# A change to a kernel

A Trainium2 kernel in raw Bass. Each change is traced through the code before it is run; then its result is given, and at the end why.

## The inputs

The reference program's inputs, by name, type and shape:

~~~text
x: float32 [16, 256, 512]
ctx_2048: float32 [16, 256, 512]
g_xattn: float32 [1]
g_ffn: float32 [1]
L0_xattn_ssm_kernel: float32 [32, 512]
L0_xattn_D: float32 [32]
L0_ffn_gate_up_packed: int32 [2816, 64]
L0_ffn_gate_up_scales: float16 [4, 2816]
L0_ffn_down_packed: int32 [512, 176]
L0_ffn_down_scales: float16 [11, 512]
~~~

## The kernel

This version passes the check below. Parts that the changes do not touch are left out, as marked.

~~~python
from contextlib import ExitStack
import concourse.bass as bass
from concourse import mybir
F32 = mybir.dt.float32
F16 = mybir.dt.float16
I32 = mybir.dt.int32
ALU = mybir.AluOpType
ACT = mybir.ActivationFunctionType
AX_X = mybir.AxisListType.X
AX_XY = mybir.AxisListType.XY
RMAX = bass.bass_isa.ReduceOp.max
P = 128
BATCH, CHANNELS, L = 16, 256, 512
HD = 8
HEADS = CHANNELS // HD
LB = L // P
QUAD = 4
ROWS = QUAD * P
INNER = 1408
IC = INNER // P
GU = 2 * IC
HALF = HD * 8
EXT = HALF + 32
PAIRS = 4 * HALF + 32
SLOTS_Z = 5
LN_EPS = 1e-5
RMS_EPS = 1e-6
TB = 2
DB = IC // 2 + 1
SIZES = [2, 2] + [QUAD] * ((HEADS - QUAD) // QUAD)
GROUPS = len(SIZES)
FIRST_HEAD = [sum(SIZES[:g]) for g in range(GROUPS + 1)]
GROUP_OF = [g for g in range(GROUPS) for _ in range(SIZES[g])]
X1_SLOTS = 9
BANKS = 3
TILE_TICKS = 4
STEP_TICKS = 3
TILES = GROUPS * GU
GROUP_TICKS = GU * TILE_TICKS
STEPS = {TILE_TICKS * at + 1 + STEP_TICKS * k: (at // GU, at % GU, k) for at in range(TILES) for k in range(LB)}
SCALED = {}
for _tick in sorted(STEPS):
    if STEPS[_tick][2] < LB - 1:
        SCALED[STEPS[_tick]] = len(SCALED) + 1
TICKS = {}
def place(tick, stage, *what):
    TICKS.setdefault(int(tick), []).append((stage,) + what)
for _at in range(GROUPS * IC):
# ... lines 49 to 52 left out
HEAD_TICKS = GROUP_TICKS // QUAD
WINDOWS = [None, None, 0, 34] + [GROUP_TICKS * (2 + n // QUAD) - 10 - (QUAD - n % QUAD) * HEAD_TICKS
                                 for n in range(HEADS - QUAD)]
WINDOWS.append(WINDOWS[-1] + HEAD_TICKS)
WINDOW = [(0, "add_attention", -1), (0, "load_taps", 1), (0, "conv", 0, 0, 0), (1, "weigh", 0, 0), (3, "sum", 0, 0), (2, "scale_c", 1),
          (3, "norm_scalars", -1), (4, "normalise", -1), (4, "conv", 0, 1, 0), (5, "conv", 0, 1, 1), (6, "weigh", 0, 1), (7, "sum", 0, 1),
          (6, "turn_c", 1), (1, "load_c", 2), (7, "take_c", 1), (7, "turn_x", -1), (8, "pairs", 1, 0), (8, "x_high", -1),
          (8, "conv", 0, 2, 0), (9, "conv", 0, 2, 1), (9, "x_low", -1), (10, "conv", 0, 2, 2), (10, "pairs", 1, 1),
          (11, "weigh", 0, 2), (12, "sum", 0, 2), (11, "high", 1, 0), (11, "make_q", 1), (12, "low", 1, 0), (13, "high", 1, 1),
          (2, "load_x", 2), (14, "conv", 0, 3, 0), (15, "turn_q", 1), (15, "conv", 0, 3, 1), (16, "take_q", 1),
          (15, "stats", 2), (15, "low", 1, 1), (16, "conv", 0, 3, 2), (17, "conv", 0, 3, 3), (18, "weigh", 0, 3), (19, "sum", 0, 3),
          (18, "scalars", 2), (21, "turn_out", 0)]
for _n in range(2, HEADS + 1):
    _wide = WINDOWS[_n + 1] - WINDOWS[_n] if _n < HEADS else HEAD_TICKS
    for _at, _stage, _shift, *_rest in WINDOW:
        _own = _n + _shift
        if _own < HEADS and (_shift >= 0 or _n > 2):
            place(WINDOWS[_n] + _at * _wide // HEAD_TICKS, _stage, _own, *_rest)
DOWN_CHUNKS = [0, 1, 2, 3, 5, 6, 7, 7, 10, 11, 11]
SQUARE_AT, MEAN_AT, FINISH_AT = 12, 13, 16
def place_down(tick, head, chunks, square, mean, finish):
    for c in range(IC):
        place(tick + chunks[c], "down", head, c)
    place(tick + square, "square_y", head)
    place(tick + mean, "y_scalars", head)
    place(tick + finish, "finish", head)
for _n in range(HEADS - QUAD):
    _g = GROUP_OF[_n]
    _i = _n - FIRST_HEAD[_g] + (0 if _g > 1 else 2 - _g)
    place_down(GROUP_TICKS * (_g + 1) + 8 + HEAD_TICKS * _i, _n, DOWN_CHUNKS, SQUARE_AT, MEAN_AT, FINISH_AT)
for _i in range(QUAD):
    place_down(GROUP_TICKS * GROUPS + 8 + IC * _i, HEADS - QUAD + _i, range(IC), IC, IC + 1, IC + 2)
LAST_TICK = max(TICKS) + 1
GATE_BATCHES = [(0, 2), (2, 2), (4, 2), (6, 2), (8, 2), (10, 1)]
DOWN_BATCHES = [(0, 2), (2, 2), (4, 2)]
MAX_COLS = 2 * 2 * P
GATE_AT = {4: 3, 13: 4, 22: 5}
DOWN_AT = {60: 0, 84: 1, 110: 2}
for _tick, _batch in GATE_AT.items():
    place(_tick, "unpack_gate", _batch)
for _tick, _batch in DOWN_AT.items():
    place(_tick, "unpack_down", _batch)
place(28, "split_scales")
place(32, "store_scales")
place(40, "spread_scales")
DOWN_STEPS = 2 * len(DOWN_BATCHES) + 4
def gate_words(batch):
    first, count = GATE_BATCHES[batch]
    return LB * first * 2 * P // 4, LB * count * 2 * P // 4
def columns(g):
    first = FIRST_HEAD[g] % QUAD
    return slice(first * P, (first + SIZES[g]) * P)
def wait(eng, sem, count):
    if not isinstance(count, int) or count > 0:
        eng.wait_ge(sem, count)
def flamingo_block(nc, x, ctx, g_xattn, g_ffn, taps, skip, gu_packed, gu_scales, dn_packed, dn_scales,
                   identity, out):
    with ExitStack() as es:
        def sb(name, shape, dt):
            return es.enter_context(nc.sbuf_tensor(name, shape, dt))
        def ps(name, shape, dt=F32):
            return es.enter_context(nc.psum_tensor(name, shape, dt))
        def sem(name):
            return es.enter_context(nc.semaphore(name))
        toeplitz = nc.dram_tensor("toeplitz_taps", [HEADS, 2, P + L], F16, kind="Internal").ap()
        tap_scale = nc.dram_tensor("tap_scale", [HEADS + QUAD, 1], F32, kind="Internal").ap()
        dn_rows = nc.dram_tensor("dn_rows", [2, IC, L], F16, kind="Internal").ap()
        w_gu = sb("w_gu", [P, LB, 2 * INNER], F16)
        w_dn = sb("w_dn", [P, 2, IC, L], F16)
        ident = sb("ident", [P, P], F32)
        x_in = sb("x_in", [P, 4, L], F32)
# ... lines 124 to 132 left out
        o_cols = sb("o_cols", [P, 2, LB, P], F32)
# ... lines 134 to 136 left out
        x1 = sb("x1", [P, X1_SLOTS, L], F32)
# ... lines 138 to 156 left out
        GW = LB * 2 * INNER // 4
        DW = DB * L // 4
        VW = LB * MAX_COLS // 4
        DN = TB * L // 4
# ... lines 161 to 173 left out
        odd_low = h_odd[:, 0:2 * GW].rearrange("p (c s) -> p c s", c=IC)
        def h_at(g, part, c, rows):
            if g < 2:
                return (first_h, second_h)[g][:, part, c, rows]
            if g % 2 == 0:
                return h_even[:, part, c, rows]
            return (odd_high, odd_low)[part][:, c, rows]
        PEAK, CPOW, CREC, MEAN, VAR, VE, RS, QS, QB, RF, MEAN2, VAR2, VE2, RS2, QB2, NEG, NEG2 = range(17)
        (MINUS_HALF, TANH_X, TANH_F, MAX_W, MAX_D, PEAK_W, PEAK_D, POW_W, POW_D, REC_W, REC_D, NORM_W, NORM_D,
         SPARE, H_S, INV, INV2, EPS3) = range(18)
        def col(n):
            return const[:, n:n + 1]
        sums = ps("gate_up", [P, BANKS, ROWS])
        y_sum = ps("y_sum", [P, L])
        conv_banks = [ps("conv", [P, 2, 512]), sums[:, 0:2]]
        def conv_home(head, n):
            return conv_banks[n % 2 if head < 2 else 0]
        def tile_bank(g, tile):
            return sums[:, (g * GU + tile) % BANKS, columns(g)]
        def y_home(head):
            spared = head - (HEADS - QUAD)
            return sums[:, spared - 1, :] if spared > 0 else y_sum[:, :]
        turn_a = ps("turn_a", [P, 512])
# ... lines 197 to 206 left out
        z_zeroed = sem("z_zeroed")
        zeroed, k_step, w_small, tanh_done = sem("zeroed"), sem("k_step"), sem("w_small"), sem("tanh_done")
        bits_done, w_scaled, scales_split, rows_stored = (
            sem("bits_done"), sem("w_scaled"), sem("scales_split"), sem("rows_stored"))
        step_ready, step_done, step_scaled = sem("step_ready"), sem("step_done"), sem("step_scaled")
        dn_spread = sem("dn_spread")
        c_peak, x_moments, c_clamped, x_aggr, c_pow, var_ready, c_recip = (
            sem("c_peak"), sem("x_moments"), sem("c_clamped"), sem("x_aggr"), sem("c_pow"), sem("var_ready"),
            sem("c_recip"))
        rs_ready, q_scale, q_affine, row_factor = sem("rs_ready"), sem("q_scale"), sem("q_affine"), sem("row_factor")
        c_rows_ready, q_rows_ready, c_turned, q_turned = (
            sem("c_rows_ready"), sem("q_rows_ready"), sem("c_turned"), sem("q_turned"))
        c_cols_ready, q_cols_ready, pairs_ready, pairs_hi, pairs_lo = (
            sem("c_cols_ready"), sem("q_cols_ready"), sem("pairs_ready"), sem("pairs_hi"), sem("pairs_lo"))
        conv_done, z_filled, o_ready = sem("conv_done"), sem("z_filled"), sem("o_ready")
        out_turned, x1_ready, x1_moments, x1_aggr, var2_ready, rs2_ready, xn_affine = (
            sem("out_turned"), sem("x1_ready"), sem("x1_moments"), sem("x1_aggr"), sem("var2_ready"),
            sem("rs2_ready"), sem("xn_affine"))
        xn_rows_ready, xn_turned, xn_hi, xn_lo = (
            sem("xn_rows_ready"), sem("xn_turned"), sem("xn_hi"), sem("xn_lo"))
        gate_done, up_done, silu_done, h_ready, h_hi, h_lo = (
            sem("gate_done"), sem("up_done"), sem("silu_done"), sem("h_ready"), sem("h_hi"), sem("h_lo"))
        y_done, squared, mean_square, y_rs, y_scale, out_ready = (
            sem("y_done"), sem("squared"), sem("mean_square"), sem("y_rs"), sem("y_scale"), sem("out_ready"))
        def small(head, c, n=1):
            return head_small[:, head % 4, c:c + n]
        def spread(ap, step, count):
            a = [list(pair) for pair in ap.ap]
            return bass.AP(tensor=ap.tensor, offset=ap.offset, ap=[a[0], a[1], [step, count], a[2]])
        block = es.enter_context(nc.Block())
        def rows_of(tensor, head, half):
            return tensor[8 * half:8 * half + 8, head * HD:head * HD + HD, :].rearrange("b i l -> i b l")
        def load_x(eng, head):
            wait(eng, x1_ready, head - 3)
            for half in range(2):
                eng.dma_start(x_in[64 * half:64 * half + 64, head % 4, :],
                              rows_of(x, head, half)).then_inc(x_loaded[head % 4], 16)
        @block.sync
        def _(sp):
            def load_c(head):
                wait(sp, c_turned, head - 1)
                for half in range(2):
                    sp.dma_start(c_in[64 * half:64 * half + 64, head % 2, :],
                                 rows_of(ctx, head, half)).then_inc(c_loaded[head % 2], 16)
            def load_taps(head):
                wait(sp, conv_done, (head - 1) * LB)
                first = toeplitz[head:head + 1, 0, 1:1 + L]
                windows = bass.AP(tensor=first.tensor, offset=first.offset, ap=[[1, P], [P + L, 2], [1, L]])
                sp.dma_start(t_in[:, head % 2, :, :], windows).then_inc(t_loaded[head % 2], 16)
            def load_factors():
                first = tap_scale[0:HEADS, 0:1]
                everywhere = bass.AP(tensor=first.tensor, offset=first.offset, ap=[[0, P], [1, HEADS]])
                sp.dma_start(tap_factor[:, :], everywhere).then_inc(factor_loaded, 16)
            def store(head):
                sp.wait_ge(out_ready, head + 1)
                for half in range(2):
                    sp.dma_start(rows_of(out, head, half),
                                 x1[64 * half:64 * half + 64, head % X1_SLOTS, :]).then_inc(stored[head % X1_SLOTS], 16)
            def store_scales():
                sp.wait_ge(scales_split, 5)
                sp.dma_start(dn_rows.rearrange("a g o -> a (g o)").rearrange("a (p c) -> p a c", p=P),
                             scale16[:, :, :]).then_inc(rows_stored, 16)
            def spread_scales():
                sp.wait_ge(rows_stored, 16)
                for part in range(2):
                    for half in range(2):
                        row = dn_rows[part:part + 1, half, :]
                        everywhere = bass.AP(tensor=row.tensor, offset=row.offset,
                                             ap=[[0, P // 2], [2 * L, DB - 1], [1, L]])
                        sp.dma_start(dn_scale[64 * half:64 * half + 64, part, 0:DB - 1, :],
                                     everywhere).then_inc(dn_spread, 16)
                row = dn_rows[0:1, IC - 1, :]
                everywhere = bass.AP(tensor=row.tensor, offset=row.offset, ap=[[0, P], [IC * L, 2], [1, L]])
                sp.dma_start(dn_scale[:, :, DB - 1, :], everywhere).then_inc(dn_spread, 16)
# ... lines 281 to 302 left out
            for tick in range(LAST_TICK):
                for stage, *what in TICKS.get(tick, []):
# ... lines 305 to 314 left out
                    elif stage == "spread_scales":
                        spread_scales()
            for n in range(X1_SLOTS):
                sp.wait_ge(stored[n], 32 * len(range(n, HEADS, X1_SLOTS)))
        @block.tensor
        def _(pe):
            turned = {"c": 0, "q": 0, "out": 0, "x": 0}
            def turn(bank, src, done):
                for b in range(LB):
                    mm = pe.transpose(bank[:, P * b:P * b + P], src[:, b], ident[:, :])
                mm.then_inc(done, 1)
            def turn_c(head):
                wait(pe, c_cols_ready, turned["c"] * 2)
                wait(pe, x1_ready, turned["out"])
                pe.wait_ge(c_rows_ready, head + 1)
                turn(turn_a, c_in[:, head % 2, :].rearrange("p (b t) -> p b t", b=LB), c_turned)
                turned["c"] += 1
            def turn_q(head):
                wait(pe, q_cols_ready, turned["q"] * 2)
                wait(pe, xn_lo, turned["x"])
                pe.wait_ge(q_rows_ready, head + 1)
                turn(turn_b, q_rows[:, :].rearrange("p (b t) -> p b t", b=LB), q_turned)
                turned["q"] += 1
            def turn_out(head):
                wait(pe, c_cols_ready, turned["c"] * 2)
                wait(pe, x1_ready, turned["out"])
                pe.wait_ge(o_ready, (head + 1) * LB)
                turn(turn_a, o_cols[:, head % 2], out_turned)
                turned["out"] += 1
            def turn_x(head):
                wait(pe, q_cols_ready, turned["q"] * 2)
                wait(pe, xn_lo, turned["x"])
                pe.wait_ge(xn_rows_ready, head + 1)
                turn(turn_b, xn_rows[:, :].rearrange("p (b t) -> p b t", b=LB), xn_turned)
                turned["x"] += 1
            def conv(head, n, b):
                if b == 0:
                    wait(pe, z_filled, (head * LB + n - (head < 2)) * 3)
                    if n == 0:
                        pe.wait_ge(t_loaded[head % 2], (head // 2 + 1) * 16)
                    if n % 2 == 0:
                        pe.wait_ge(pairs_lo, head * 2 + n // 2 + 1)
                for part, moving in ((0, (pair_hi, pair_lo)), (1, (pair_hi,))):
                    w = t_in[:, head % 2, part, (n - b) * P:(n - b + 1) * P]
                    for m in moving:
                        for half in range(2):
                            mm = pe.matmul(conv_home(head, n)[:, half, 0:PAIRS], w, m[:, head % 2, 2 * b + half, :],
                                           start=(b == 0 and part == 0 and m is pair_hi),
                                           stop=(b == n and part == 1))
                if b == n:
                    mm.then_inc(conv_done, 1)
            def gate_up_step(g, tile, k):
                at = g * GU + tile
                if k > 0:
                    pe.wait_ge(step_scaled, SCALED[g, tile, k - 1])
                else:
# ... lines 371 to 375 left out
                    if at >= BANKS:
                        pe.wait_ge(h_ready if (at - BANKS) % 2 else silu_done, (at - BANKS) // 2 + 1)
                bank = tile_bank(g, tile)
                w = w_gu[:, k, tile * P:(tile + 1) * P]
# ... lines 380 to 383 left out
                if k < LB - 1:
                    mm.then_inc(step_done, 1)
                elif tile % 2:
                    mm.then_inc(up_done, 1)
                else:
                    mm.then_inc(gate_done, 1)
            def down(head, c):
                g = GROUP_OF[head]
                s = head - FIRST_HEAD[g]
                if c == 0:
                    if head == 0:
                        pe.wait_ge(w_scaled, len(GATE_BATCHES) + DOWN_STEPS)
                    if head <= HEADS - QUAD:
                        wait(pe, out_ready, head)
                    elif head == HEADS - QUAD + 1:
                        pe.wait_ge(silu_done, GROUPS * IC)
                        pe.wait_ge(h_ready, GROUPS * IC)
                if s == 0:
                    pe.wait_ge(h_lo, g * IC + c + 1)
                bank = y_home(head)
                rows = slice(s * P, s * P + P)
                pe.matmul(bank, h_at(g, 0, c, rows), w_dn[:, 0, c, :], start=(c == 0), stop=False)
                pe.matmul(bank, h_at(g, 0, c, rows), w_dn[:, 1, c, :], start=False, stop=False)
                mm = pe.matmul(bank, h_at(g, 1, c, rows), w_dn[:, 0, c, :], start=False, stop=(c == IC - 1))
                if c == IC - 1:
                    mm.then_inc(y_done, 1)
            pe.wait_ge(ident_in, 16)
            turn_c(0)
            turn_q(0)
            turn_c(1)
            for n in range(3):
                for b in range(n + 1):
                    conv(0, n, b)
            turn_q(1)
            for b in range(LB):
                conv(0, 3, b)
            pe.wait_ge(q_cols_ready, 4)
            pe.wait_ge(w_small, 2)
            pe.transpose(turn_b[0:32, 0:P], peaks_at[:, :], ident[:, :]).then_inc(peaks_turned, 1)
            turn_out(0)
            conv(1, 0, 0)
            pe.wait_ge(peaks_wide, 2)
            pe.transpose(turn_b[:, P:P + 32], peaks_row[:, 0:P], ident[0:32, 0:32]).then_inc(peaks_turned, 1)
            conv(1, 1, 0)
            conv(1, 1, 1)
            pe.wait_ge(w_small, 3)
            turn_x(0)
            for b in range(3):
                conv(1, 2, b)
            turn_c(2)
            for b in range(LB):
                conv(1, 3, b)
            turn_q(2)
            turn_out(1)
            turn_x(1)
            for tick in range(LAST_TICK):
                step = STEPS.get(tick)
                if step:
                    gate_up_step(*step)
                for stage, *what in TICKS.get(tick, []):
                    if stage == "conv":
                        conv(*what)
                    elif stage == "turn_c":
                        turn_c(*what)
                    elif stage == "turn_q":
                        turn_q(*what)
                    elif stage == "turn_out":
                        turn_out(*what)
                    elif stage == "turn_x":
                        turn_x(*what)
                    elif stage == "down":
                        down(*what)
        @block.scalar
        def _(act):
            def scale_c(head):
                act.wait_ge(c_recip, head + 1)
                act.activation(c_in[:, head % 2, :], c_in[:, head % 2, :], ACT.Copy,
                               scale=small(head, CREC)).then_inc(c_rows_ready, 1)
            def make_q(head):
                wait(act, q_turned, head)
                act.wait_ge(q_affine, head + 1)
                act.activation(q_rows[:, :], x_in[:, head % 4, :], ACT.Identity, scale=small(head, QS),
                               bias=small(head, QB)).then_inc(q_rows_ready, 1)
            def extend(dst, bank, done, scale):
                src = bank[:, :].rearrange("p (g c) -> p g c", c=HALF)
                act.activation(dst[:, :, 0:HALF], src, ACT.Copy, scale=scale).then_inc(done, 1)
                act.activation(dst[:, :, HALF:EXT], src[:, :, 0:EXT - HALF], ACT.Copy, scale=scale).then_inc(done, 1)
            def take_c(head):
                wait(act, pairs_ready, head * 4)
                act.wait_ge(c_turned, head + 1)
                extend(c_cols, turn_a, c_cols_ready, 32.0)
            def take_q(head):
                wait(act, z_filled, (head - 1) * LB * 3)
                act.wait_ge(q_turned, head + 1)
                extend(q_cols[:, head % 2], turn_b, q_cols_ready, 1.0)
            def pairs_high(head, n):
                if n == 0:
                    wait(act, conv_done, (head - 1) * LB)
                act.wait_ge(pairs_ready, head * 4 + 2 * n + 2)
                act.activation(pair_hi[:, head % 2, 4 * n:4 * n + 4, :], pair32[:, 4 * n:4 * n + 4, :],
                               ACT.Copy).then_inc(pairs_hi, 1)
            def normalise(head):
                wait(act, xn_turned, head)
                act.wait_ge(xn_affine, head + 1)
                act.activation(xn_rows[:, :].rearrange("p (t k m) -> p t k m", t=LB, k=2),
                               x1[:, head % X1_SLOTS, :].rearrange("p (t m k) -> p t k m", t=LB, k=2),
                               ACT.Identity, scale=small(head, RS2),
                               bias=small(head, QB2)).then_inc(xn_rows_ready, 1)
            def x_high(head):
                act.wait_ge(xn_turned, head + 1)
                at = head % QUAD * P
                act.activation(xn_cols[:, GROUP_OF[head] % 2, 0, :, at:at + P],
                               turn_b[:, :].rearrange("p (b r) -> p b r", b=LB), ACT.Copy).then_inc(xn_hi, 1)
            def silu(g, u):
                pair = g * IC + u
                if pair >= 2:
                    act.wait_ge(h_lo, pair - 1)
                act.wait_ge(gate_done, pair + 1)
                act.activation(silu_g[:, pair % 2, columns(g)], tile_bank(g, 2 * u), ACT.Silu,
                               scale=step_scale[:, LB - 1, u:u + 1]).then_inc(silu_done, 1)
            def rescale(g, tile, k):
                u, up = tile // 2, tile % 2
                if g == 0 and tile == 0 and k == 0:
                    act.wait_ge(step_ready, 6)
                act.wait_ge(step_done, SCALED[g, tile, k])
                bank = tile_bank(g, tile)
                act.activation(bank, bank, ACT.Copy,
                               scale=step_scale[:, k, up * IC + u:up * IC + u + 1]).then_inc(step_scaled, 1)
            def h_high(g, u):
                pair = g * IC + u
                if u == 0 and g >= 2:
                    act.wait_ge(y_done, FIRST_HEAD[g - 1])
                act.wait_ge(h_ready, pair + 1)
                act.activation(h_at(g, 0, u, slice(0, SIZES[g] * P)), silu_g[:, pair % 2, columns(g)],
                               ACT.Copy).then_inc(h_hi, 1)
            def square_y(head):
                wait(act, squared, head * 2)
                wait(act, mean_square, head - 1)
                act.wait_ge(y_done, head + 1)
                act.activation(square[:, :], y_home(head), ACT.Square,
                               scale=L ** -0.5, accum_out=tile_small[:, head % 2, 0:1]).then_inc(squared, 2)
            load_x(act, 0)
            act.dma_start(ident[:, :], identity).then_inc(ident_in, 16)
            act.dma_start(gate_scales[:, :, :], gu_scales).then_inc(scales_in, 16)
            act.dma_start(scales[:, :], dn_scales).then_inc(scales_in, 16)
            head_words = gate_words(0)[1]
            act.dma_start(packed_gu[:, 0:head_words], gu_packed[:, 0:head_words]).then_inc(gu_loaded[0], 16)
            scale_c(0)
            take_c(0)
            make_q(0)
            take_q(0)
            scale_c(1)
            pairs_high(0, 0)
            pairs_high(0, 1)
            take_c(1)
            act.dma_start(packed_gu[:, head_words:GW], gu_packed[:, head_words:GW]).then_inc(gu_loaded[1], 16)
            act.dma_start(packed_dn, dn_packed).then_inc(dn_loaded, 16)
            act.wait_ge(small_in, 32)
            act.activation(col(TANH_X), col(TANH_X), ACT.Tanh).then_inc(tanh_done, 1)
            act.activation(col(TANH_F), col(TANH_F), ACT.Tanh).then_inc(tanh_done, 1)
            make_q(1)
            take_q(1)
            pairs_high(1, 0)
            pairs_high(1, 1)
            normalise(0)
            x_high(0)
            scale_c(2)
            make_q(2)
            take_c(2)
            take_q(2)
            pairs_high(2, 0)
            pairs_high(2, 1)
            normalise(1)
            x_high(1)
            for tick in range(LAST_TICK):
                step = STEPS.get(tick)
                if step:
                    g, tile, k = step
                    if k < LB - 1:
                        rescale(g, tile, k)
                    elif tile % 2 == 0:
                        silu(g, tile // 2)
                for stage, *what in TICKS.get(tick, []):
                    if stage == "scale_c":
                        scale_c(*what)
                    elif stage == "make_q":
                        make_q(*what)
                    elif stage == "take_c":
                        take_c(*what)
                    elif stage == "take_q":
                        take_q(*what)
                    elif stage == "high":
                        pairs_high(*what)
                    elif stage == "normalise":
                        normalise(*what)
                    elif stage == "x_high":
                        x_high(*what)
                    elif stage == "square_y":
# ... lines 582 to 585 left out
        def _(pool):
            def pairs(head, n):
                if n == 0:
                    wait(pool, pairs_hi, head * 2)
                    wait(pool, pairs_lo, head * 2)
                    pool.wait_ge(c_cols_ready, head * 2 + 2)
                g = slice(4 * n, 4 * n + 4)
                first = c_cols[:, g, 0:HALF]
                pool.tensor_tensor(pair32[:, g, 0:4 * HALF].rearrange("p g (d c) -> p g d c", d=4),
                                   spread(first, 0, 4), spread(first, 8, 4), ALU.mult).then_inc(pairs_ready, 1)
                pool.tensor_tensor(pair32[:, g, 4 * HALF:PAIRS], c_cols[:, g, 0:32], c_cols[:, g, 32:64],
                                   ALU.mult).then_inc(pairs_ready, 1)
            def pairs_low(head, n):
                pool.wait_ge(pairs_hi, head * 2 + n + 1)
                g = slice(4 * n, 4 * n + 4)
                pool.tensor_tensor(pair_lo[:, head % 2, g, :], pair32[:, g, :], pair_hi[:, head % 2, g, :],
                                   ALU.subtract).then_inc(pairs_lo, 1)
            def q_scalars(head):
                pool.wait_ge(var_ready, 2 * head + 2)
                pool.tensor_tensor(small(head, RS), small(head, VE), col(MINUS_HALF), ALU.pow).then_inc(rs_ready, 1)
                pool.wait_ge(c_recip, head + 1)
                pool.wait_ge(rs_ready, head + 1)
                pool.tensor_tensor(small(head, QS), small(head, RS), small(head, CPOW), ALU.mult).then_inc(q_scale, 1)
                pool.wait_ge(q_scale, head + 1)
                pool.tensor_tensor(small(head, QB), small(head, NEG), small(head, QS), ALU.mult).then_inc(q_affine, 1)
            def attention_factor(head):
                if head == 0:
                    pool.wait_ge(factor_loaded, 16)
                pool.wait_ge(c_recip, head + 1)
                pool.tensor_tensor(small(head, RF), small(head, CPOW), tap_factor[:, head:head + 1],
                                   ALU.mult).then_inc(row_factor, 1)
            def norm_scalars(head):
                pool.wait_ge(var2_ready, 2 * head + 2)
                pool.tensor_tensor(small(head, RS2), small(head, VE2), col(MINUS_HALF), ALU.pow).then_inc(rs2_ready, 1)
                pool.wait_ge(rs2_ready, head + 1)
                pool.tensor_tensor(small(head, QB2), small(head, NEG2), small(head, RS2), ALU.mult).then_inc(xn_affine, 1)
            def h_low(g, u):
                pair = g * IC + u
                pool.wait_ge(h_hi, pair + 1)
                rows = slice(0, SIZES[g] * P)
                pool.tensor_tensor(h_at(g, 1, u, rows), silu_g[:, pair % 2, columns(g)], h_at(g, 0, u, rows),
                                   ALU.subtract).then_inc(h_lo, 1)
            def y_scalars(head):
                pool.wait_ge(squared, 2 * head + 2)
                pool.tensor_tensor(tile_small[:, head % 2, 1:2], tile_small[:, head % 2, 0:1], col(EPS3),
                                   ALU.add).then_inc(mean_square, 1)
                pool.wait_ge(mean_square, head + 1)
                pool.tensor_tensor(tile_small[:, head % 2, 2:3], tile_small[:, head % 2, 1:2], col(MINUS_HALF),
                                   ALU.pow).then_inc(y_rs, 1)
                wait(pool, out_ready, head - 1)
                pool.wait_ge(y_rs, head + 1)
                pool.tensor_tensor(tile_small[:, head % 2, 3:4], tile_small[:, head % 2, 2:3], col(TANH_F),
                                   ALU.mult).then_inc(y_scale, 1)
# ... lines 639 to 678 left out
        def _(dve):
            def stats(head):
                n = head
                dve.wait_ge(c_loaded[head % 2], (head // 2 + 1) * 32)
                dve.tensor_reduce(small(head, PEAK), c_in[:, head % 2, :], AX_X, ALU.max,
                                  apply_absolute_value=True).then_inc(c_peak, 1)
                dve.wait_ge(x_loaded[head % 4], (head // 4 + 1) * 32)
                dve.bn_stats(bn[:, 0, :], x_in[:, head % 4, :]).then_inc(x_moments, 1)
                dve.wait_ge(x_moments, n + 1)
                dve.wait_ge(c_peak, n + 1)
                dve.tensor_scalar(small(head, PEAK), small(head, PEAK), 2.0 ** -60, None, ALU.max).then_inc(c_clamped, 1)
                dve.bn_aggr(small(head, MEAN, 2), bn[:, 0, :]).then_inc(x_aggr, 1)
                dve.wait_ge(c_clamped, n + 1)
                dve.tensor_scalar(small(head, CPOW).bitcast(I32), small(head, PEAK).bitcast(I32), 0x7F800000, None,
                                  ALU.bitwise_and).then_inc(c_pow, 1)
                dve.wait_ge(x_aggr, n + 1)
                dve.tensor_scalar(small(head, NEG), small(head, MEAN), -1.0, None, ALU.mult).then_inc(var_ready, 1)
                dve.tensor_scalar(small(head, VE), small(head, VAR), LN_EPS, 1024.0, ALU.add, ALU.mult).then_inc(var_ready, 1)
                dve.wait_ge(c_pow, n + 1)
                dve.reciprocal(small(head, CREC), small(head, CPOW)).then_inc(c_recip, 1)
            def weigh(head, n):
                m = head * LB + n
                if n == 0:
                    dve.wait_ge(q_cols_ready, head * 2 + 2)
                wait(dve, o_ready, m - 1)
                dve.wait_ge(conv_done, m + 1)
                conv_bank = conv_home(head, n)
                y = conv_bank[:, :, 0:HALF]
                ql = q_cols[:, head % 2, 2 * n:2 * n + 2, 0:HALF]
                first, second = z[:, n % 2, :, :, 0], z[:, n % 2, :, :, 1]
                dve.tensor_tensor(spread(first[:, :, 0:HALF], 2 * (HALF + 8), 4), spread(y, HALF, 4), spread(ql, 0, 4),
                                  ALU.mult).then_inc(z_filled, 1)
                dve.tensor_tensor(spread(second[:, :, 0:HALF], 2 * HALF, 3),
                                  spread(conv_bank[:, :, HALF:2 * HALF], HALF, 3),
                                  spread(q_cols[:, head % 2, 2 * n:2 * n + 2, 8:8 + HALF], 8, 3),
                                  ALU.mult).then_inc(z_filled, 1)
                dve.tensor_tensor(spread(second[:, :, 3 * HALF:3 * HALF + 32], 2 * 32, 2),
                                  spread(conv_bank[:, :, 4 * HALF:PAIRS], 0, 2),
                                  spread(q_cols[:, head % 2, 2 * n:2 * n + 2, 32:64], 32, 2),
                                  ALU.mult).then_inc(z_filled, 1)
            def sum_terms(head, n):
                m = head * LB + n
                if n == 0:
                    wait(dve, out_turned, head - 1)
                dve.wait_ge(z_filled, 3 * m + 3)
                dve.tensor_reduce(o_cols[:, head % 2, n, :].rearrange("p (g c) -> p g c", g=2),
                                  z[:, n % 2].rearrange("p g (s c) w -> p g c s w", s=SLOTS_Z), AX_XY,
                                  ALU.add).then_inc(o_ready, 1)
            def add_attention(head):
                n = head
                wait(dve, stored[head % X1_SLOTS], head // X1_SLOTS * 32)
                dve.wait_ge(row_factor, n + 1)
                dve.wait_ge(out_turned, n + 1)
                dve.scalar_tensor_tensor(x1[:, head % X1_SLOTS, :], turn_a[:, :], small(head, RF), x_in[:, head % 4, :],
                                         ALU.mult, ALU.add).then_inc(x1_ready, 1)
                dve.wait_ge(x1_ready, n + 1)
                dve.bn_stats(bn[:, 1, :], x1[:, head % X1_SLOTS, :]).then_inc(x1_moments, 1)
                dve.wait_ge(x1_moments, n + 1)
                dve.tensor_copy(small(head, VE2), small(head, VE2))
                dve.bn_aggr(small(head, MEAN2, 2), bn[:, 1, :]).then_inc(x1_aggr, 1)
                dve.wait_ge(x1_aggr, n + 1)
                dve.tensor_scalar(small(head, NEG2), small(head, MEAN2), -1.0, None, ALU.mult).then_inc(var2_ready, 1)
                dve.tensor_scalar(small(head, VE2), small(head, VAR2), LN_EPS, 2.0 ** -16, ALU.add,
                                  ALU.mult).then_inc(var2_ready, 1)
            def x_low(head):
                dve.wait_ge(xn_hi, head + 1)
                at, parity = head % QUAD * P, GROUP_OF[head] % 2
                dve.tensor_tensor(xn_cols[:, parity, 1, :, at:at + P],
                                  turn_b[:, :].rearrange("p (b r) -> p b r", b=LB),
                                  xn_cols[:, parity, 0, :, at:at + P], ALU.subtract).then_inc(xn_lo, 1)
            def make_h(g, u):
                pair = g * IC + u
                dve.wait_ge(up_done, pair + 1)
                dve.wait_ge(silu_done, pair + 1)
                rows = silu_g[:, pair % 2, columns(g)]
                dve.scalar_tensor_tensor(rows, tile_bank(g, 2 * u + 1), step_scale[:, LB - 1, IC + u:IC + u + 1], rows,
                                         ALU.mult, ALU.mult).then_inc(h_ready, 1)
            def finish(head):
                dve.wait_ge(y_scale, head + 1)
                rows = x1[:, head % X1_SLOTS, :]
                dve.scalar_tensor_tensor(rows, y_home(head), tile_small[:, head % 2, 3:4], rows, ALU.mult,
                                         ALU.add).then_inc(out_ready, 1)
# ... lines 761 to 789 left out
            def gate_weights(batch):
                first, count = GATE_BATCHES[batch]
                at, n = gate_words(batch)
                dve.wait_ge(gu_loaded[batch > 0], 16)
                if batch > 0:
                    dve.wait_ge(w_scaled, batch)
                words, size, sign = packed_gu[:, at:at + n], sizes[0][:, 0:n], signs[0][:, 0:n]
                dve.tensor_scalar(words[64:P], words[64:P], 4, None, ALU.logical_shift_right).then_inc(bits_done, 1)
                dve.wait_ge(bits_done, bits[0] + 1)
                dve.tensor_scalar(size, words, 0x07070707, None, ALU.bitwise_and).then_inc(bits_done, 1)
                dve.tensor_scalar(sign, words, 3, 0x40404040, ALU.logical_shift_left,
                                  ALU.bitwise_and).then_inc(bits_done, 1)
                dve.wait_ge(bits_done, bits[0] + 3)
                dve.tensor_tensor(size, size, sign, ALU.bitwise_or).then_inc(bits_done, 1)
                dve.wait_ge(bits_done, bits[0] + 4)
                half = count * P // 2
                for late in range(2):
                    start = first * P + late * half
                    dve.tensor_scalar(gate_words_out[:, :, start:start + half], size.rearrange("p (b j) -> p b j", b=LB),
                                      1 if late else 9, -0x71FF7200, ALU.logical_shift_left,
                                      ALU.bitwise_and).then_inc(bits_done, 1)
                bits[0] += 6
                dve.wait_ge(bits_done, bits[0])
                cols = slice(first * 2 * P, (first + count) * 2 * P)
                dve.tensor_scalar(w_gu[:, :, cols], w_gu[:, :, cols], 2.0 ** 14, None, ALU.mult).then_inc(w_scaled, 1)
            def down_weights(batch):
# ... lines 816 to 824 left out
                for part in range(2):
# ... lines 826 to 832 left out
                    if last:
                        for k in range(2):
                            rows = slice(64 * k, 64 * k + 64)
                            dve.tensor_tensor(w_dn[rows, part, IC - 1, :], values[rows, 1, k, :],
                                              dn_scale[rows, part, DB - 1, :], ALU.mult).then_inc(w_scaled, 1)
            def split_scales():
                normed, rest, scaled = (scale_parts[:, n, :] for n in (0, 1, 2))
                dve.tensor_scalar(normed, scales[:, :], col(NORM_D), None, ALU.mult).then_inc(scales_split, 1)
                dve.wait_ge(scales_split, 1)
                dve.tensor_scalar(scaled, normed, 2.0 ** 15 + 1, None, ALU.mult).then_inc(scales_split, 1)
                dve.wait_ge(scales_split, 2)
                dve.tensor_tensor(rest, scaled, normed, ALU.subtract).then_inc(scales_split, 1)
                dve.wait_ge(scales_split, 3)
                dve.tensor_tensor(scale16[:, 0, :], scaled, rest, ALU.subtract).then_inc(scales_split, 1)
                dve.wait_ge(scales_split, 4)
                dve.tensor_tensor(scale16[:, 1, :], normed, scale16[:, 0, :], ALU.subtract).then_inc(scales_split, 1)
# ... lines 849 to 870 left out
            dve.tensor_tensor(kp_split[:, 1, :], kp[:, :], kp_split[:, 0, :], ALU.subtract).then_inc(k_step, 1)
            stats(1)
            dve.wait_ge(scales_in, 32)
            dve.tensor_reduce(peaks_at[:, 0:1], gate_scales[:, :, :], AX_XY, ALU.max,
                              apply_absolute_value=True).then_inc(w_small, 1)
            dve.tensor_reduce(peaks_at[:, 1:2], scales[:, :], AX_X, ALU.max, apply_absolute_value=True).then_inc(w_small, 1)
            gate_weights(0)
            dve.wait_ge(z_zeroed, 1)
            weigh(0, 0)
            sum_terms(0, 0)
            dve.wait_ge(tanh_done, 2)
            dve.tensor_scalar(k_small[:, 3:4], k_small[:, 4:5], const[0:HEADS, TANH_X:TANH_X + 1], 2.0 ** -10, ALU.mult,
                              ALU.mult).then_inc(k_step, 1)
            weigh(0, 1)
            sum_terms(0, 1)
            dve.tensor_scalar(gate_zeros[:, :, :], gate_scales[:, :, :], 0.0, 2.0 ** -64, ALU.is_equal,
                              ALU.mult).then_inc(step_ready, 1)
            weigh(0, 2)
            sum_terms(0, 2)
            dve.wait_ge(step_ready, 1)
            dve.tensor_tensor(gate_s[:, :, :], gate_scales[:, :, :], gate_zeros[:, :, :], ALU.add).then_inc(step_ready, 1)
            weigh(0, 3)
            sum_terms(0, 3)
            dve.wait_ge(step_ready, 2)
            dve.reciprocal(gate_zeros[:, 0:LB - 1, :], gate_s[:, 1:LB, :]).then_inc(step_ready, 1)
            dve.wait_ge(peaks_turned, 1)
            dve.tensor_reduce(peaks_row[:, P:P + 1], turn_b[0:32, 0:P], AX_X, ALU.max).then_inc(peaks_wide, 1)
            dve.wait_ge(step_ready, 3)
            dve.tensor_tensor(step_scale[:, 0:LB - 1, :], gate_s[:, 0:LB - 1, :], gate_zeros[:, 0:LB - 1, :],
                              ALU.mult).then_inc(step_ready, 1)
            dve.wait_ge(peaks_wide, 1)
            wide = peaks_row[:, P:P + 1]
            wide = bass.AP(tensor=wide.tensor, offset=wide.offset, ap=[list(wide.ap[0]), [0, P]])
            dve.tensor_copy(peaks_row[:, 0:P], wide).then_inc(peaks_wide, 1)
            dve.tensor_scalar(step_scale[:, LB - 1, 0:IC], gate_s[:, LB - 1, 0:IC], 2.0 ** -8, None,
                              ALU.mult).then_inc(step_ready, 1)
            add_attention(0)
            peaks, powers, recips = (const[:, n:n + 2] for n in (PEAK_W, POW_W, REC_W))
            dve.wait_ge(peaks_turned, 2)
            dve.tensor_scalar(peaks, turn_b[:, P:P + 2], 2.0 ** -24, None, ALU.max).then_inc(w_small, 1)
            weigh(1, 0)
            stats(2)
            sum_terms(1, 0)
            dve.wait_ge(w_small, 3)
            dve.tensor_scalar(powers.bitcast(I32), peaks.bitcast(I32), 0x7F800000, None,
                              ALU.bitwise_and).then_inc(w_small, 1)
            dve.wait_ge(w_small, 4)
            dve.reciprocal(recips, powers).then_inc(w_small, 1)
            weigh(1, 1)
            sum_terms(1, 1)
            dve.wait_ge(w_small, 5)
            dve.tensor_scalar(col(NORM_D), col(REC_D), 2.0 ** 14, None, ALU.mult).then_inc(w_small, 1)
            dve.tensor_scalar(col(H_S), col(REC_W), col(REC_W), 2.0 ** -18, ALU.mult, ALU.mult).then_inc(w_small, 1)
            dve.tensor_scalar(col(INV), col(REC_W), col(REC_W), col(REC_D), ALU.mult, ALU.mult).then_inc(w_small, 1)
            x_low(0)
            dve.wait_ge(w_small, 8)
            dve.tensor_scalar(col(INV2), col(INV), 2.0 ** -10, None, ALU.mult).then_inc(w_small, 1)
            dve.tensor_scalar(step_scale[:, LB - 1, IC:GU], gate_s[:, LB - 1, IC:GU], col(H_S), None,
                              ALU.mult).then_inc(step_ready, 1)
            weigh(1, 2)
            sum_terms(1, 2)
            dve.wait_ge(w_small, 9)
            dve.tensor_scalar(col(EPS3), col(INV2), col(INV2), RMS_EPS, ALU.mult, ALU.mult).then_inc(w_small, 1)
            weigh(1, 3)
            sum_terms(1, 3)
            add_attention(1)
            gate_weights(1)
            x_low(1)
            gate_weights(2)
            stats(3)
            dve.wait_ge(w_small, 10)
            for tick in range(LAST_TICK):
                for stage, *what in TICKS.get(tick, []):
                    if stage == "make_h":
# ... lines 945 to 963 left out
def kernel(x, ctx_2048, g_xattn, g_ffn, L0_xattn_ssm_kernel, L0_xattn_D, L0_ffn_gate_up_packed, L0_ffn_gate_up_scales,
# ... lines 965 to 972 left out
    def byte_columns(words):
        return np.ascontiguousarray(words).view(np.uint8).T
    def interleaved(columns):
        half = columns.shape[-1] // 2
        return np.stack([columns[..., :half], columns[..., half:]], axis=-1).reshape(columns.shape)
# ... lines 978 to 985 left out
    def packed_words(columns):
        return np.ascontiguousarray(columns).view(np.int32)
# ... lines 988 to 1003 left out
    aps = [nc.dram_tensor(n, a.shape, mybir.dt.from_np(a.dtype), kind="ExternalInput").ap() for n, a in arrays.items()]
    out = nc.dram_tensor("out", (BATCH, CHANNELS, L), F32, kind="ExternalOutput").ap()
# ... lines 1006 to 1009 left out
~~~

## The check

Each version is built for the chip and then run in the instruction-level simulator with its race detector on. The run must end, and the outputs must be finite and agree with the reference within bounds. A version can fail by a data race, a semaphore race, a deadlock, NaN or inf, wrong values, a read of memory that it has not written, or a refusal by the build. The simulator fills memory that was never written with NaN and refuses most reads of bytes that still belong to an earlier tile.

## Change 1, to the kernel above

~~~diff
--- before.py
+++ after.py
@@ -32,6 +32,7 @@
 FIRST_HEAD = [sum(SIZES[:g]) for g in range(GROUPS + 1)]
 GROUP_OF = [g for g in range(GROUPS) for _ in range(SIZES[g])]
 X1_SLOTS = 9
+EARLY = 4
 BANKS = 3
 TILE_TICKS = 4
 STEP_TICKS = 3
@@ -66,6 +67,8 @@
     _wide = WINDOWS[_n + 1] - WINDOWS[_n] if _n < HEADS else HEAD_TICKS
     for _at, _stage, _shift, *_rest in WINDOW:
         _own = _n + _shift
+        if _own < EARLY and _stage in ("sum", "turn_out"):
+            _stage = "gather" if _stage == "sum" else "none"
         if _own < HEADS and (_shift >= 0 or _n > 2):
             place(WINDOWS[_n] + _at * _wide // HEAD_TICKS, _stage, _own, *_rest)
 DOWN_CHUNKS = [0, 1, 2, 3, 5, 6, 7, 7, 10, 11, 11]
@@ -87,14 +90,14 @@
 DOWN_BATCHES = [(0, 2), (2, 2), (4, 2)]
 MAX_COLS = 2 * 2 * P
 GATE_AT = {4: 3, 13: 4, 22: 5}
-DOWN_AT = {60: 0, 84: 1, 110: 2}
+DOWN_AT = {40: 0, 56: 1, 72: 2}
 for _tick, _batch in GATE_AT.items():
     place(_tick, "unpack_gate", _batch)
 for _tick, _batch in DOWN_AT.items():
     place(_tick, "unpack_down", _batch)
-place(28, "split_scales")
-place(32, "store_scales")
-place(40, "spread_scales")
+place(14, "split_scales")
+place(18, "store_scales")
+place(26, "spread_scales")
 DOWN_STEPS = 2 * len(DOWN_BATCHES) + 4
 def gate_words(batch):
     first, count = GATE_BATCHES[batch]
@@ -325,7 +328,8 @@
                 mm.then_inc(done, 1)
             def turn_c(head):
                 wait(pe, c_cols_ready, turned["c"] * 2)
-                wait(pe, x1_ready, turned["out"])
+                if turned["out"]:
+                    pe.wait_ge(x1_ready, EARLY + turned["out"])
                 pe.wait_ge(c_rows_ready, head + 1)
                 turn(turn_a, c_in[:, head % 2, :].rearrange("p (b t) -> p b t", b=LB), c_turned)
                 turned["c"] += 1
@@ -337,10 +341,19 @@
                 turned["q"] += 1
             def turn_out(head):
                 wait(pe, c_cols_ready, turned["c"] * 2)
-                wait(pe, x1_ready, turned["out"])
+                if turned["out"]:
+                    pe.wait_ge(x1_ready, EARLY + turned["out"])
                 pe.wait_ge(o_ready, (head + 1) * LB)
                 turn(turn_a, o_cols[:, head % 2], out_turned)
                 turned["out"] += 1
+            def gather(head, n):
+                wait(pe, x1_ready, head)
+                pe.wait_ge(z_filled, (head * LB + n + 1) * 3)
+                terms = [(s, w) for s in range(SLOTS_Z) for w in range(2) if (s, w) != (SLOTS_Z - 1, 1)]
+                for at, (s, w) in enumerate(terms):
+                    mm = pe.matmul(y_sum[:, n * P:n * P + P], z[:, n % 2, :, s * HALF:s * HALF + HALF, w], ident[:, :],
+                                   start=(at == 0), stop=(at == len(terms) - 1))
+                mm.then_inc(o_ready, 1)
             def turn_x(head):
                 wait(pe, q_cols_ready, turned["q"] * 2)
                 wait(pe, xn_lo, turned["x"])
@@ -393,6 +406,7 @@
                 if c == 0:
                     if head == 0:
                         pe.wait_ge(w_scaled, len(GATE_BATCHES) + DOWN_STEPS)
+                        pe.wait_ge(x1_ready, EARLY)
                     if head <= HEADS - QUAD:
                         wait(pe, out_ready, head)
                     elif head == HEADS - QUAD + 1:
@@ -411,30 +425,38 @@
             turn_c(0)
             turn_q(0)
             turn_c(1)
-            for n in range(3):
-                for b in range(n + 1):
-                    conv(0, n, b)
+            conv(0, 0, 0)
+            conv(0, 1, 0)
+            conv(0, 1, 1)
+            gather(0, 0)
+            for b in range(3):
+                conv(0, 2, b)
             turn_q(1)
+            gather(0, 1)
             for b in range(LB):
                 conv(0, 3, b)
             pe.wait_ge(q_cols_ready, 4)
             pe.wait_ge(w_small, 2)
             pe.transpose(turn_b[0:32, 0:P], peaks_at[:, :], ident[:, :]).then_inc(peaks_turned, 1)
-            turn_out(0)
+            gather(0, 2)
+            gather(0, 3)
             conv(1, 0, 0)
             pe.wait_ge(peaks_wide, 2)
             pe.transpose(turn_b[:, P:P + 32], peaks_row[:, 0:P], ident[0:32, 0:32]).then_inc(peaks_turned, 1)
             conv(1, 1, 0)
             conv(1, 1, 1)
+            turn_c(2)
+            gather(1, 0)
+            for b in range(3):
+                conv(1, 2, b)
+            gather(1, 1)
             pe.wait_ge(w_small, 3)
             turn_x(0)
-            for b in range(3):
-                conv(1, 2, b)
-            turn_c(2)
             for b in range(LB):
                 conv(1, 3, b)
             turn_q(2)
-            turn_out(1)
+            gather(1, 2)
+            gather(1, 3)
             turn_x(1)
             for tick in range(LAST_TICK):
                 step = STEPS.get(tick)
@@ -449,6 +471,8 @@
                         turn_q(*what)
                     elif stage == "turn_out":
                         turn_out(*what)
+                    elif stage == "gather":
+                        gather(*what)
                     elif stage == "turn_x":
                         turn_x(*what)
                     elif stage == "down":
@@ -719,7 +743,7 @@
             def sum_terms(head, n):
                 m = head * LB + n
                 if n == 0:
-                    wait(dve, out_turned, head - 1)
+                    wait(dve, out_turned, head - 1 - EARLY)
                 dve.wait_ge(z_filled, 3 * m + 3)
                 dve.tensor_reduce(o_cols[:, head % 2, n, :].rearrange("p (g c) -> p g c", g=2),
                                   z[:, n % 2].rearrange("p g (s c) w -> p g c s w", s=SLOTS_Z), AX_XY,
@@ -728,8 +752,12 @@
                 n = head
                 wait(dve, stored[head % X1_SLOTS], head // X1_SLOTS * 32)
                 dve.wait_ge(row_factor, n + 1)
-                dve.wait_ge(out_turned, n + 1)
-                dve.scalar_tensor_tensor(x1[:, head % X1_SLOTS, :], turn_a[:, :], small(head, RF), x_in[:, head % 4, :],
+                if head < EARLY:
+                    dve.wait_ge(o_ready, (head + 1) * LB)
+                else:
+                    dve.wait_ge(out_turned, head - EARLY + 1)
+                rows = y_sum if head < EARLY else turn_a
+                dve.scalar_tensor_tensor(x1[:, head % X1_SLOTS, :], rows[:, :], small(head, RF), x_in[:, head % 4, :],
                                          ALU.mult, ALU.add).then_inc(x1_ready, 1)
                 dve.wait_ge(x1_ready, n + 1)
                 dve.bn_stats(bn[:, 1, :], x1[:, head % X1_SLOTS, :]).then_inc(x1_moments, 1)
@@ -877,20 +905,16 @@
             gate_weights(0)
             dve.wait_ge(z_zeroed, 1)
             weigh(0, 0)
-            sum_terms(0, 0)
             dve.wait_ge(tanh_done, 2)
             dve.tensor_scalar(k_small[:, 3:4], k_small[:, 4:5], const[0:HEADS, TANH_X:TANH_X + 1], 2.0 ** -10, ALU.mult,
                               ALU.mult).then_inc(k_step, 1)
             weigh(0, 1)
-            sum_terms(0, 1)
             dve.tensor_scalar(gate_zeros[:, :, :], gate_scales[:, :, :], 0.0, 2.0 ** -64, ALU.is_equal,
                               ALU.mult).then_inc(step_ready, 1)
             weigh(0, 2)
-            sum_terms(0, 2)
             dve.wait_ge(step_ready, 1)
             dve.tensor_tensor(gate_s[:, :, :], gate_scales[:, :, :], gate_zeros[:, :, :], ALU.add).then_inc(step_ready, 1)
             weigh(0, 3)
-            sum_terms(0, 3)
             dve.wait_ge(step_ready, 2)
             dve.reciprocal(gate_zeros[:, 0:LB - 1, :], gate_s[:, 1:LB, :]).then_inc(step_ready, 1)
             dve.wait_ge(peaks_turned, 1)
@@ -910,14 +934,12 @@
             dve.tensor_scalar(peaks, turn_b[:, P:P + 2], 2.0 ** -24, None, ALU.max).then_inc(w_small, 1)
             weigh(1, 0)
             stats(2)
-            sum_terms(1, 0)
             dve.wait_ge(w_small, 3)
             dve.tensor_scalar(powers.bitcast(I32), peaks.bitcast(I32), 0x7F800000, None,
                               ALU.bitwise_and).then_inc(w_small, 1)
             dve.wait_ge(w_small, 4)
             dve.reciprocal(recips, powers).then_inc(w_small, 1)
             weigh(1, 1)
-            sum_terms(1, 1)
             dve.wait_ge(w_small, 5)
             dve.tensor_scalar(col(NORM_D), col(REC_D), 2.0 ** 14, None, ALU.mult).then_inc(w_small, 1)
             dve.tensor_scalar(col(H_S), col(REC_W), col(REC_W), 2.0 ** -18, ALU.mult, ALU.mult).then_inc(w_small, 1)
@@ -928,11 +950,9 @@
             dve.tensor_scalar(step_scale[:, LB - 1, IC:GU], gate_s[:, LB - 1, IC:GU], col(H_S), None,
                               ALU.mult).then_inc(step_ready, 1)
             weigh(1, 2)
-            sum_terms(1, 2)
             dve.wait_ge(w_small, 9)
             dve.tensor_scalar(col(EPS3), col(INV2), col(INV2), RMS_EPS, ALU.mult, ALU.mult).then_inc(w_small, 1)
             weigh(1, 3)
-            sum_terms(1, 3)
             add_attention(1)
             gate_weights(1)
             x_low(1)
~~~

### Trace

1. Hunks in order.
 - `EARLY = 4` is a new constant.
 - WINDOW loop: for `_own < 4`, "sum" becomes "gather" and "turn_out" becomes "none".
 - `DOWN_AT`, `split_scales`, `store_scales` and `spread_scales` move to earlier ticks.
 - `turn_c` and `turn_out`: the guard on `turn_a` becomes `x1_ready` at `EARLY + turned["out"]`, or nothing while no head has been turned out.
 - New `gather` on the PE reads `z` and `ident`, writes `y_sum` and increments `o_ready`.
 - `down(0, 0)` gains a wait on `x1_ready`.
 - PE prelude: gathers are inserted, `turn_out(0)` and `turn_out(1)` go, and `turn_c(2)` moves ahead of `turn_x(0)`.
 - PE dispatch gains "gather".
 - `sum_terms` shifts its `out_turned` count by 4.
 - `add_attention` reads `y_sum` for heads 0 to 3 and waits on `o_ready`.
 - DVE prelude: eight `sum_terms` calls are removed.
 The ACT and Pool streams have no edited line apart from the shared ticks.

2. Does `gather` compute the same rows? The stationary operand `z[:, n % 2, :, s*HALF:s*HALF+HALF, w]` has 2 × 64 = 128 columns and `ident` is 128 × 128. The Trainium skill's matmul page gives `lhsT.T @ rhs`, so each term adds a transposed slice into `y_sum[:, n*P:n*P+P]`. The nine terms omit slot 4, w = 1. `weigh` writes `second` up to 3·64 + 64 = 256 elements, so that omitted slot is never filled with a product. The old path summed it too, so it held zeros. For n = 0 to 3 the columns are 0–127 up to 384–511, one 2 KiB bank. Each group is complete before the next starts, so `start` clearing the bank's bits loses no open sum. The arithmetic holds.

3. Is `z` reused too early? `weigh` has `wait(dve, o_ready, m - 1)`. At m = 2 it needs `o_ready` 1, which is `gather(0, 0)`, the reader of `z[:, 0]`. At m = 3 it needs 2, and at m = 15 it needs 14, the gather of m = 13. `gather` itself waits for `z_filled` at 3(m + 1). Both directions are covered by those two waits.

4. Can `o_ready`, now raised by two engines, be met by the wrong increment? The PE gives counts 1 to 16 and the DVE starts at `sum_terms(4, 0)`. The DVE reaches `add_attention(3)` first in window 4 (offset 0 against "sum" at 3), with `dve.wait_ge(o_ready, 16)`. All PE increments precede the first DVE one, so the counts do not mix.

5. Is `y_sum` overwritten early? `gather(1, 0)` waits for `x1_ready` 1, so `add_attention(0)` has read the bank. `gather(3, 0)` waits for 3. `down(0, 0)` stands at tick 88 + 8 + 44 = 140 and waits for `x1_ready` 4. `out_turned` counts: `sum_terms(6, 0)` waits for 1, which is `turn_out(4)`, the previous user of `o_cols[:, 0]`. These counts agree.

6. Next, the PE prelude against the other streams, with waits run by hand. PE: `turn_c(0)`, `turn_q(0)`, `turn_c(1)`, `conv(0, 0, 0)`, `conv(0, 1, *)`, then `gather(0, 0)` needing `z_filled` 3. DVE `weigh(0, 0)` needs `conv_done` 1 and `q_cols_ready` 2, both available. `conv(0, 2, *)` needs `z_filled` 3. `turn_q(1)` needs `q_rows_ready` 2 from ACT `make_q(1)`, which comes after the tanh pair and has nothing ahead of it that needs the PE beyond `c_turned` 2 and `q_turned` 1. `gather(0, 1)` needs `z_filled` 6; DVE `weigh(0, 1)` follows `tanh_done` 2. `conv(0, 3, *)` needs 6. This part advances.

7. Continuing: the peaks transpose needs `q_cols_ready` 4 and `w_small` 2; both come. `gather(0, 2)` and `gather(0, 3)` need `z_filled` 9 and 12; DVE `weigh(0, 3)` needs `o_ready` 2 and `conv_done` 4. DVE then meets `peaks_turned` 1, raises `peaks_wide` to 2, and `add_attention(0)` meets `o_ready` 4. PE `conv(1, 0, 0)`, the second peaks transpose and `conv(1, 1, *)` (`z_filled` 12) all go on.

8. The next PE call is the moved `turn_c(2)`. Its waits are `c_cols_ready` at 2·2 = 4 (met by `take_c(1)`), no `x1_ready` since `turned["out"]` is 0, and `pe.wait_ge(c_rows_ready, head + 1)`, that is 3. Who raises `c_rows_ready` to 3? The only printed increment is in ACT `scale_c`, once per call. `scale_c(0)` and `scale_c(1)` give 2; `scale_c(2)` gives 3.

9. Where is `scale_c(2)` on ACT? The unchanged prelude reads `pairs_high(1, 1)`, `normalise(0)`, `x_high(0)`, `scale_c(2)`, `make_q(2)`. `x_high(0)` begins with `act.wait_ge(xn_turned, head + 1)`, that is 1. `xn_turned` is raised to 1 only by PE `turn_x(0)`. In the new PE order `turn_x(0)` comes after `turn_c(2)`, `gather(1, 0)`, `conv(1, 2, *)`, `gather(1, 1)` and a wait on `w_small` 3. The old PE order had `turn_x(0)` first and `turn_c(2)` afterwards, so the old pair agreed with ACT.

10. Could either side slip past? A wait in an engine's stream holds what follows; the skill's PSUM page describes ScalarE's queue as strict FIFO, and the PE's only reordering pulls weight loads ahead of matmuls. So `scale_c(2)` cannot precede `x_high(0)`, and `turn_x(0)` cannot precede `turn_c(2)`. Could a window stage supply `scale_c(2)`? `(2, "scale_c", 1)` with n = 2 places head 3 first, and it lies in the tick loop behind the prelude. The cycle is: PE at `c_rows_ready` 3, held by ACT at `xn_turned` 1, held by PE.

11. Remaining places, briefly. The earlier down-scale ticks keep their own waits (`scales_split` 5, `rows_stored` 16); `down_weights` is partly left out, so its waits on `dn_spread` are not judged. These all lie in the tick loop, which the PE never enters.

12. Weighing: dataflow, counts and bank use of the gathers hold up. The fault is the PE call order in the prelude, independent of timing: the PE waits at `turn_c(2)` for `scale_c(2)`, which sits behind `x_high(0)`, which needs `turn_x(0)` behind that same `turn_c(2)`. No printed access before that point is unordered or unwritten. The expected outcome is a deadlock.

Verdict before the run: it deadlocks (chance of passing: 3 in 100).

### Result

The version was refused by the build.

~~~text
AssertionError: matmul: the stationary operand (lhsT) lowers to [[2560, 128], [640, 2], [2, 64]], which must be a [K, M] pattern with exactly one free dimension (got 3 dims including the partition dim); slice or rearrange lhsT so its free dims merge (the compiler back end: "RHS AP can only have one free dimension")
  line 1026, in kernel: flamingo_block(nc, *aps, out)
  line 322, in flamingo_block: @block.tensor
  line 431, in _: gather(0, 0)
  line 354, in gather: mm = pe.matmul(y_sum[:, n * P:n * P + P], z[:, n % 2, :, s * HALF:s * HALF + HALF, w], ident[:, :],
~~~

## Trying a fix

The build refuses the `lhsT` of `gather(0, 0)`. In `[[2560, 128], [640, 2], [2, 64]]` the first pair is partitions; the rest are two groups 640 elements apart and 64 columns at step 2. They merge only if the group step were 2 × 64 = 128. The change's new `z[:, n % 2, :, s * HALF:s * HALF + HALF, w]` set this off; step 2 counted 128 columns but not free dimensions. This repair feeds one group per matmul and keeps output rows `64 * g + c`. Regrouping `z` slot by slot instead would break the writes in `weigh` at 72-column steps, which cross slots. Steps 8 to 10 hold too: moved `turn_c(2)` awaits `scale_c(2)`, behind `x_high(0)`, which needs the later `turn_x(0)`. That line must follow `turn_x(0)`.

~~~diff
--- before.py
+++ after.py
@@ -351,7 +351,9 @@
                 pe.wait_ge(z_filled, (head * LB + n + 1) * 3)
                 terms = [(s, w) for s in range(SLOTS_Z) for w in range(2) if (s, w) != (SLOTS_Z - 1, 1)]
-                for at, (s, w) in enumerate(terms):
-                    mm = pe.matmul(y_sum[:, n * P:n * P + P], z[:, n % 2, :, s * HALF:s * HALF + HALF, w], ident[:, :],
-                                   start=(at == 0), stop=(at == len(terms) - 1))
+                for half in range(2):
+                    for at, (s, w) in enumerate(terms):
+                        mm = pe.matmul(y_sum[64 * half:64 * half + 64, n * P:n * P + P],
+                                       z[:, n % 2, half, s * HALF:s * HALF + HALF, w], ident[:, :],
+                                       start=(at == 0), stop=(at == len(terms) - 1))
                 mm.then_inc(o_ready, 1)
             def turn_x(head):
@@ -446,5 +448,4 @@
             conv(1, 1, 0)
             conv(1, 1, 1)
-            turn_c(2)
             gather(1, 0)
             for b in range(3):
@@ -453,4 +454,5 @@
             pe.wait_ge(w_small, 3)
             turn_x(0)
+            turn_c(2)
             for b in range(LB):
                 conv(1, 3, b)
~~~

Each stationary operand now has the single free pair `[2, 64]`. The halves write partitions 0 to 63 and 64 to 127, separate quadrants, so each `start` clears only its own half, and `o_ready` still rises once, after the last matmul. Moving `turn_c(2)` breaks the cycle. Risks are the build's treatment of an output starting at partition 64, the unprinted dtype of `z`, and left-out buffers that the earlier scale ticks may share. Passing is somewhat more likely than not. Chance of passing: 62 in 100.

The patched version passed the check.

The run confirms that the build accepts one group per matmul, output at partition 64 included, and that the check passes; the patched version was not run on a chip. For the check the patch cures the refusal. It gives up the early `turn_c(2)` and doubles the matmuls of `gather`. "That line must follow `turn_x(0)`" is too strong: `scale_c(2)` before `normalise(0)` would also break the cycle. No run tested the move alone.

## Why change 1 failed

In a matmul without `perf_mode=DoubleRow`, as here, a stationary operand has exactly one free dimension once its dimensions are merged; the build's message gives this rule. Before the change the terms were summed by `tensor_reduce` on the DVE, and `turn` passed plain slices of 128 columns. The second fault, read from the code and not shown alone by a run, has its own rule: no wait in one stream may need an increment that another stream places behind a wait on a later call of the first.

On a chip. The build refuses this version, so no program exists and nothing reaches a chip.

The trace in hindsight. Step 2 went wrong. It called the slice a stationary operand of "2 × 64 = 128 columns" and closed with "The arithmetic holds": it counted elements and did not ask whether the two free dimensions merge. The sum that it describes is right, and the patched version keeps it, one group at a time. Step 12's "dataflow, counts and bank use of the gathers hold up" leaves out the same question.

Steps 8 to 10 hold: the cycle is in the printed code, but the build refused first, so no run reached it. Step 12 ranked it first without asking whether the build accepts each new operand. The patched version removes the cycle and the refusal together, so its pass does not show either hunk to be needed by itself; the refusal is shown by the message and the cycle only by the reading.

To carry over. When a change makes a slice with several dimensions the stationary operand of a matmul, write out its steps and counts and check that the free dimensions merge into one, not only that the columns number 128. Do this before ranking a run-time fault first.
